# A change to a kernel

A Trainium2 kernel in raw Bass. Each change is traced through the code before it is run; then its result is given, and at the end why.

## The inputs

From the reference program:

~~~python
kernel_name = 'mk_macaron_d1_jaxref_r2_6da5e8'
~~~

The reference program's inputs, by name, type and shape:

~~~text
L0_attn_x: float32 [8, 1024, 512]
L0_attn_Wq: float32 [512, 512]
L0_attn_bq: float32 [512]
L0_attn_Wk: float32 [512, 512]
L0_attn_bk: float32 [512]
L0_attn_Wv: float32 [512, 512]
L0_attn_bv: float32 [512]
L0_attn_Wo: float32 [512, 512]
L0_attn_bo: float32 [512]
L0_ffn_w_router: float32 [512, 32]
L0_ffn_w_gate: float32 [32, 512, 512]
L0_ffn_w_up: float32 [32, 512, 512]
L0_ffn_w_down: float32 [32, 512, 512]
~~~

## The kernel

This version passes the check below. Parts that the changes do not touch are left out, as marked.

~~~python
import concourse.bass as bass
from concourse import mybir
from contextlib import ExitStack
F32 = mybir.dt.float32
F32R = mybir.dt.float32r
BF16 = mybir.dt.bfloat16
I32 = mybir.dt.int32
U32 = mybir.dt.uint32
ALU = mybir.AluOpType
ACT = mybir.ActivationFunctionType
AX = mybir.AxisListType
P = 128
B, L, D = 8, 1024, 512
T = B * L
# ... lines 15 to 23 stand in the diff
KF = F // P
TJ = 4
GROUP = TJ * P
NG = T // GROUP
EPS = 1e-5
BANK = 512
def past(count):
    return max(count, 0) if isinstance(count, int) else count
def work_out(eng, *counts):
    for count in counts:
        if not isinstance(count, int):
            eng.compute_val(count)
def rounds(eng, n, body):
    assert n % 2 == 0 and n >= 4
    body(0, 0)
    body(0, 1)
    if n > 4:
        with eng.Fori(1, n // 2 - 1) as i:
            body(i, 0)
            body(i, 1)
    body(n // 2 - 1, 0)
    body(n // 2 - 1, 1)
def after_first(i, par):
    return not isinstance(i, int) or 2 * i + par > 0
def rounds_ahead(eng, n, body):
    def pair(i, more=True):
        body(i, 0, (i, 1), (i + 1, 0) if more else None)
        body(i, 1, (i + 1, 0) if more else None, (i + 1, 1) if more else None)
# ... lines 52 to 55 left out
def rounds_deep(eng, n, body):
    def pair(i, left=2):
        rs = [(i + k // 2, k % 2) if k // 2 <= left else None for k in range(6)]
        body(i, 0, rs[0:5])
        body(i, 1, rs[1:6])
# ... lines 61 to 65 left out
def rounds_by(depth, eng, n, body):
    assert n % depth == 0 and n >= 2 * depth
    for b in range(depth):
        body(0, b, depth)
    with eng.Fori(1, n // depth - 1) as i:
        for b in range(depth):
            body(i, b, depth)
    for b in range(depth):
        body(n // depth - 1, b, depth - 1 - b)
def rounds_out(depth, n, body):
    assert n % depth == 0
    for p in range(n):
        body(p // depth, p % depth, min(n - 1 - p, depth))
class Chain:
    def __init__(self, sem, steps):
        self.sem, self.steps = sem, steps
# ... lines 82 to 89 left out
class Space:
    def __init__(self, nc, name):
        self.nc, self.name, self.ctx, self.sems = nc, name, ExitStack(), []
    def sb(self, name, shape, dt=F32):
        return self.ctx.enter_context(self.nc.sbuf_tensor(f"{self.name}_{name}", shape, dt))
    def ps(self, name, shape, dt=F32):
        return self.ctx.enter_context(self.nc.psum_tensor(f"{self.name}_{name}", shape, dt))
    def bank(self, name, n):
        return self.ps(name, [P, BANK])[:, 0:n]
    def sem(self, name):
        self.sems.append(self.ctx.enter_context(self.nc.semaphore(f"{self.name}_{name}")))
        return self.sems[-1]
    def pair(self, make, name, *a):
        return [make(f"{name}_{i}", *a) for i in range(2)]
    def clear(self):
        nums = sorted(s.num for s in self.sems)
        lo = nums[0]
        for a, b in zip(nums, nums[1:] + [None]):
            if b != a + 1:
                self.nc.all_engine_barrier(sems_to_clear=range(lo, a + 1))
                lo = b
# ... lines 111 to 113 left out
def matmul3(nc, out, lhs, rhs, start, stop):
    nc.tensor.matmul(out, lhs[0], rhs[0], start=start, stop=False)
    nc.tensor.matmul(out, lhs[0], rhs[1], start=False, stop=False)
    return nc.tensor.matmul(out, lhs[1], rhs[0], start=False, stop=stop)
def tiles(ap):
    return ap.rearrange("(j p) n -> p j n", p=P)
def route(nc, name, moved, x_in, wr, cst, base_out, table, attn=None):
    S = Space(nc, name)
    sb, ps, sem = S.sb, S.ps, S.sem
    with S.ctx:
        ident = sb("ident", [P, P])
# ... lines 125 to 127 left out
        iota = sb("iota", [P, E])
        tokf = sb("tokf", [P, TJ])
        wr_sb = sb("wr", [P, KD, E])
        unset = sb("unset", [P, NOSLOT // P, META], I32)
        eps = sb("eps", [P, 1])
        run = sb("run", [P, E], BF16)
        x = S.pair(sb, "x", [P, TJ, D])
        xn = S.pair(sb, "xn", [P, TJ, D])
        base = S.pair(sb, "base", [P, TJ, D])
# ... lines 137 to 147 left out
        shifted = sb("shifted", [P, TJ, E])
        ex = sb("ex", [P, TJ, E])
# ... lines 150 to 161 left out
        tp = S.pair(ps, "tp", [P, KD, P])
        logits = S.bank("logits", TJ * E).rearrange("p (j e) -> p j e", e=E)
        posp = S.bank("posp", TJ * E).rearrange("p (j e) -> p j e", e=E)
        s_const = sem("s_const")
# ... lines 166 to 179 left out
        s_tp = sem("s_tp")
# ... lines 181 to 216 left out
        met = (s_const, 16 * n_const)
# ... lines 218 to 223 left out
        def _(sp):
            if attn:
                sp.dma_start(sums[:, :], sums_in).then_inc(s_sums, 16)
            sp.dma_start(ident[:, :], cst["ident"]).then_inc(s_const, 16)
            sp.dma_start(trif[:, :], cst["tri"]).then_inc(s_const, 16)
            sp.dma_start(iota[:, :], cst["iota"]).then_inc(s_const, 16)
            sp.dma_start(tokf[:, :], cst["tok"]).then_inc(s_const, 16)
            sp.dma_start(wr_sb[:, :, :], wr.rearrange("(k p) e -> p k e", p=P)).then_inc(s_const, 16)
            if attn:
                sp.dma_start(bo_sb[:, :], bo.rearrange("(o n) -> o n", o=1).broadcast_to([P, D])).then_inc(s_const, 16)
                sp.dma_start(wraw[:, :, :], woT.rearrange("(k p) n -> p k n", p=P)).then_inc(s_const, 16)
# ... lines 235 to 237 left out
            def load(i, par):
                sp.wait_ge(s_xn, past(TJ * (2 * i + par - 1)))
                sp.wait_ge(s_base, past(TJ * (2 * i + par - 1)))
                sp.dma_start(x[par][:, :, :], x_ap(x_in, i, par)).then_inc(s_x[par], 16)
            def load_ao(i, par):
                sp.wait_ge(s_ao_lo, past(2 * i + par - 1))
# ... lines 244 to 253 left out
            def step(i, par, ahead):
# ... lines 255 to 284 left out
        def _(pool):
# ... lines 286 to 299 left out
            def scatter(r, par):
# ... lines 301 to 303 left out
                for j in range(TJ):
                    nc.gpsimd.indirect_dma_start(
                        out=table[0:NOSLOT, :], out_offset=bass.IndirectOffsetOnAxis(ap=slot_i[par][:, j:j + 1], axis=0),
                        in_=pay[par][:, j, :], in_offset=None,
                        bounds_check=NOSLOT - 1, oob_is_err=False).then_inc(s_scat[par], 16)
            def step(i, par, ahead):
# ... lines 310 to 325 left out
        def _(act):
# ... lines 327 to 353 left out
            def step(i, par, ahead):
# ... lines 355 to 378 left out
        def _(dve):
# ... lines 380 to 382 left out
            dve.wait_ge(s_const, 16 * n_const)
            dve.wait_ge(s_memset, 5)
            nc.vector.tensor_copy(tri[:, :], trif[:, :]).then_inc(s_setup, 1)
            if attn:
                nc.vector.tensor_copy(wo[0][:, :, :], wraw[:, :, :]).then_inc(s_wo, 1)
                dve.wait_ge(s_wo, 1)
                nc.vector.tensor_tensor(out=wo[1][:, :, :], in0=wraw[:, :, :], in1=wo[0][:, :, :].bitcast(F32),
                                        op=ALU.subtract).then_inc(s_wo, 1)
            def bias(i, par):
                dve.wait_ge(s_x[par], 16 * (i + 1))
                nc.vector.tensor_tensor(out=x[par][:, :, :], in0=x[par][:, :, :],
                                        in1=bo_sb[:, :].unsqueeze(1).broadcast_to([P, TJ, D]),
                                        op=ALU.add).then_inc(s_xb, 1)
            def measure(i, par, js):
# ... lines 397 to 400 left out
                for j in js:
                    n = TJ * r + j
                    if attn:
                        dve.wait_ge(s_op, n + 1)
                        nc.vector.tensor_tensor(out=x[par][:, j, :], in0=x[par][:, j, :], in1=op[j][:, :],
                                                op=ALU.add).then_inc(s_x2, 1)
                        dve.wait_ge(s_x2, n + 1)
                    dve.wait_ge(s_mv, past(n - 1))
                    nc.vector.bn_stats(stats[j % 2][:, :], x[par][:, j, :]).then_inc(s_stats, 1)
                    work_out(dve, n + 1, r, TJ * r)
                    dve.wait_ge(*met)
# ... lines 412 to 415 left out
            def normalise(i, par):
                r = 2 * i + par
                dve.wait_ge(s_std, r + 1)
                dve.wait_ge(s_mv, TJ * (r + 1))
                nc.vector.reciprocal(rstd[:, :], std[:, :]).then_inc(s_rstd, 1)
                nc.vector.tensor_scalar(stdh[:, :], std[:, :], 0.5, None, ALU.add).then_inc(s_stdh, 1)
                dve.wait_ge(s_rstd, r + 1)
                dve.wait_ge(s_tp, past(TJ * r - TJ))
                for j in range(TJ):
                    nc.vector.tensor_scalar(xn[par][:, j, :], x[par][:, j, :], mv[:, j, 0:1], rstd[:, j:j + 1],
                                            ALU.subtract, ALU.mult).then_inc(s_xn, 1)
                dve.wait_ge(s_stdh, r + 1)
                dve.wait_ge(s_base, past(TJ * (r - 1)))
                nc.vector.tensor_scalar(grow[par][:, :], rstd[:, :], 0.5, 1.0, ALU.mult, ALU.add).then_inc(s_lin, 1)
                nc.vector.scalar_tensor_tensor(shift[par][:, :], mv[:, :, 0], -0.5, rstd[:, :],
                                               ALU.mult, ALU.mult).then_inc(s_lin, 1)
                nc.vector.tensor_copy(hold[par][:, :, 0], mv[:, :, 0]).then_inc(s_hold, 1)
                nc.vector.reciprocal(hold[par][:, :, 1], stdh[:, :]).then_inc(s_hold, 1)
            def choose(i, par):
                r = 2 * i + par
                work_out(dve, TJ * (r + 1))
                dve.wait_ge(*met)
# ... lines 438 to 441 left out
                dve.wait_ge(*met)
# ... lines 443 to 445 left out
                nc.vector.tensor_tensor(out=shifted[:, :, :], in0=logits[:, :, :],
                                        in1=top[:, :, 0:1].broadcast_to([P, TJ, E]),
                                        op=ALU.subtract).then_inc(s_shifted, 1)
# ... lines 449 to 453 left out
                nc.vector.tensor_tensor(out=onehot[:, :, :], in0=iota[:, :].unsqueeze(1).broadcast_to([P, TJ, E]),
                                        in1=idxf[:, :].unsqueeze(2).broadcast_to([P, TJ, E]),
                                        op=ALU.is_equal).then_inc(s_onehot, 1)
            def gates(i, par):
                r = 2 * i + par
                dve.wait_ge(s_exp, r + 1)
                pick.link(nc.vector.tensor_reduce(out=den[:, :], in_=ex[:, :, :], axis=AX.X, op=ALU.add))
                pick.link(nc.vector.reciprocal(gate[:, :], den[:, :]))
                dve.wait_ge(s_onehot, r + 1)
                pick.link(nc.vector.tensor_reduce(out=seen[:, :], in_=onehot[:, :, :].rearrange("p j e -> p e j"),
                                                  axis=AX.X, op=ALU.add))
            def slots(i, par):
                r = 2 * i + par
                dve.wait_ge(s_pos, r + 1)
                nc.vector.tensor_tensor(out=run[:, :], in0=run[:, :], in1=seen[:, :], op=ALU.add).then_inc(s_run, 1)
                place.start(dve, r)
                place.link(nc.vector.tensor_tensor(out=picked[:, :, :], in0=posp[:, :, :], in1=onehot[:, :, :],
                                                   op=ALU.mult))
                place.link(nc.vector.tensor_reduce(out=pos[:, :], in_=picked[:, :, :], axis=AX.X, op=ALU.add))
                place.link(nc.vector.tensor_scalar(ok[:, :], pos[:, :], float(C), None, ALU.is_le))
                place.link(nc.vector.scalar_tensor_tensor(slot[:, :], idxf[:, :], float(CP), pos[:, :],
                                                          ALU.mult, ALU.add))
                place.link(nc.vector.scalar_tensor_tensor(slot2[:, :], slot[:, :], -1.0 - NOSLOT, ok[:, :],
                                                          ALU.add, ALU.mult))
                dve.wait_ge(s_scat[par], 16 * TJ * i)
                dve.wait_ge(s_hold, 2 * (r + 1))
                place.link(nc.vector.tensor_scalar(slot_i[par][:, :], slot2[:, :], float(NOSLOT), None, ALU.add))
                place.link(nc.vector.tensor_copy(pay[par][:, :, 0], tokf[:, :]))
                place.link(nc.vector.tensor_scalar(tokf[:, :], tokf[:, :], float(GROUP), None, ALU.add))
                place.link(nc.vector.tensor_copy(pay[par][:, :, 2:4].bitcast(F32), hold[par][:, :, :]))
                nc.vector.scalar_tensor_tensor(pay[par][:, :, 1].bitcast(F32), gate[:, :], 0.5, ok[:, :],
                                               ALU.mult, ALU.mult).then_inc(s_slots, 1)
                work_out(dve, r + 1, r + 1)
                dve.wait_ge(*met)
                dve.wait_ge(s_slots, r + 1)
                dve.wait_ge(s_run, r + 1)
            def step(i, par, ahead):
                if attn and ahead[1]:
                    normalise(*ahead[1])
# ... lines 493 to 501 left out
                else:
# ... lines 503 to 508 left out
                    if ahead[2]:
                        normalise(*ahead[2])
            for par in range(2):
# ... lines 512 to 514 left out
                if not attn or par == 0:
                    normalise(0, par)
            rounds_deep(dve, NG, step)
        @block.tensor
        def _(pe):
            pe.wait_ge(s_const, 16 * n_const)
# ... lines 521 to 524 left out
            def project(i, par, j):
# ... lines 526 to 528 left out
                pe.wait_ge(s_x2, past(n - TJ + 1))
                for k in range(KD):
                    last = matmul3(nc, op[j][:, :], [a[:, k, j * P:(j + 1) * P] for a in ao[par]],
                                   [w[:, k, :] for w in wo], k == 0, k == KD - 1)
                last.then_inc(s_op, 1)
            def turn(i, par, j):
                n = TJ * (2 * i + par) + j
                pe.wait_ge(s_xn, n + 1)
                pe.wait_ge(s_xnT, past(n - 1))
                for k in range(KD):
                    last = nc.tensor.transpose(tp[j % 2][:, k, :], xn[par][:, j, k * P:(k + 1) * P], ident[:, :])
                last.then_inc(s_tp, 1)
            def products(i, par, j):
# ... lines 542 to 545 left out
                for k in range(KD):
                    last = nc.tensor.matmul(logits[:, j, :], xnT[j % 2][:, k, :], wr_sb[:, k, :],
                                            start=k == 0, stop=k == KD - 1)
                last.then_inc(s_logits, 1)
            def positions(i, par):
# ... lines 551 to 554 left out
                for j in range(TJ):
                    nc.tensor.matmul(posp[:, j, :], tri[:, :], onehot[:, j, :], start=True, stop=False)
                    for before in range(j):
                        nc.tensor.matmul(posp[:, j, :], ones[:, :], onehot[:, before, :], start=False, stop=False)
                    last = nc.tensor.matmul(posp[:, j, :], ones[:, :], run[:, :], start=False, stop=True)
                last.then_inc(s_pos, 1)
            def step(i, par, ahead):
                for j in range(TJ + 1):
                    if attn and ahead[2] and j < TJ:
                        project(*ahead[2], j)
                    if ahead[1] and j < TJ:
                        turn(*ahead[1], j)
                    if j == (1 if attn else 0):
                        positions(i, par)
                    if ahead[1] and j > 0:
                        products(*ahead[1], j - 1)
            if attn:
                for par in range(2):
                    for j in range(TJ):
                        project(0, par, j)
            for j in range(TJ + 1):
                if j < TJ:
                    turn(0, 0, j)
                if j > 0:
                    products(0, 0, j - 1)
            rounds_deep(pe, NG, step)
def experts(nc, name, moved, rows, table, wg, wu, wd, cst):
# ... lines 582 to 608 stand in the diff
        s_xh = sem("s_xh")
        s_xl = sem("s_xl")
        s_gu = sem("s_gu")
        s_sg = sem("s_sg")
        s_af = sem("s_af")
        s_ah = sem("s_ah")
        s_al = sem("s_al")
        s_y = sem("s_y")
        s_yc = sem("s_yc")
# ... lines 618 to 623 stand in the diff
            return DEPTH * i + b
        def turns(i, b):
# ... lines 626 to 680 stand in the diff
                scatter(i, b)
            gather(0, 0)
            gather(0, 1)
            rounds_by(DEPTH, pool, E, step)
            for b in range(DEPTH):
                pool.wait_ge(s_out[b], 16 * CT * (E // DEPTH))
        def hi_weight(act, w, i, b):
            e, par = number(i, b), b % 2
            act.wait_ge(s_raw[w][par], 16 * (turns(i, b) + 1))
            act.wait_ge(s_gu, past(KF * (e - 1)))
            act.wait_ge(s_y, past(CT * (e - 1)))
            nc.scalar.activation(split[w][par][0][:, :, :], raw[w][par][:, :, :], ACT.Copy).then_inc(s_hi, 1)
        def lo_weight(dve, w, i, b):
            e, par = number(i, b), b % 2
            dve.wait_ge(s_hi, 3 * e + w + 1)
            nc.vector.tensor_tensor(out=split[w][par][1][:, :, :], in0=raw[w][par][:, :, :],
# ... lines 697 to 707 stand in the diff
                for f in range(KF):
                    n = KF * e + f
                    act.wait_ge(s_gu, n + 1)
                    act.wait_ge(s_af, past(n - 1))
                    nc.scalar.activation(sg[f % 2][:, :], gp[f % 2][:, :], ACT.Silu).then_inc(s_sg, 1)
# ... lines 713 to 746 stand in the diff
                for f in range(KF):
# ... lines 748 to 805 stand in the diff
                n = CT * e + c
                if c == 0:
                    pe.wait_ge(s_lo, 3 * e + 3)
                pe.wait_ge(s_yc, past(n - 1))
                for f in range(KF):
# ... lines 811 to 832 stand in the diff
    S = Space(nc, name)
    sb, ps, sem = S.sb, S.ps, S.sem
    NB = 4
    NQ = 2 * KD
    NU = NQ // 2
    HALF = HD // 2
    with S.ctx:
        ident = sb("ident", [P, P])
        eps = sb("eps", [P, 1])
        cos = sb("cos", [P, L])
        sin = sb("sin", [P, L])
        w = [S.pair(sb, f"w{m}", [P, KD, D], F32R) for m in range(3)]
        wraw = [sb(f"wraw{m}", [P, KD, D]) for m in range(3)]
        bqk = [sb(f"b{m}", [P, KD]) for m in range(2)]
        bv = sb("bv", [P, D])
        x = S.pair(sb, "x", [P, TJ, D])
        xa = sb("xa", [P, TJ, D])
        stats = S.pair(sb, "stats", [P, 6])
        mv = sb("mv", [P, TJ, 2])
        std = sb("std", [P, TJ])
        rstd = sb("rstd", [P, TJ])
        xT = [S.pair(sb, f"xT{par}", [P, KD, GROUP], F32R) for par in range(2)]
        ac = S.pair(sb, "ac", [P, GROUP])
        as_ = S.pair(sb, "as", [P, GROUP])
        bc = S.pair(sb, "bc", [P, GROUP])
        bs = S.pair(sb, "bs", [P, GROUP])
        qh = [sb(f"qh{t}", [P, GROUP], F32R) for t in range(NB)]
        ql = [sb(f"ql{t}", [P, GROUP], F32R) for t in range(NB)]
        v = [sb(f"v{j}", [P, NH, HD]) for j in range(TJ)]
        tp = S.pair(ps, "tp", [P, KD, P])
        pp = [ps(f"pp{t}", [P, GROUP]) for t in range(NB)]
        vp = S.pair(ps, "vp", [P, D])
        s_ident = sem("s_ident")
        s_const = sem("s_const")
# ... lines 867 to 876 left out
        s_tp = sem("s_tp")
        s_xh = sem("s_xh")
        s_xl = sem("s_xl")
# ... lines 880 to 889 left out
        met = (s_ident, 16)
        N_CONST = 5
        ORDER = (0, 2, 1)
        def rows(ap, i, par):
            return tiles(ap[bass.ds((2 * i + par) * GROUP, GROUP), :])
        @block.sync
        def _(sp):
            def load(i, par):
                sp.wait_ge(s_xa, past(TJ * (2 * i + par - 1)))
                sp.dma_start(x[par][:, :, :], rows(x_in, i, par)).then_inc(s_x[par], 16)
            def store_q(i, par, t):
                sp.wait_ge(s_ql, NQ * (2 * i + par) + t + 1)
                out = (q_out, k_out)[t // KD]
                g, side = t % KD // 2, t % 2
                for part, s in ((0, qh), (1, ql)):
                    rows_of = out[part, bass.ds(i, 1), g * 2 * P:(g + 1) * 2 * P, par * GROUP:(par + 1) * GROUP].rearrange(
                        "o (h e d) q -> e (o h) d q", e=2, d=HALF)
                    sp.dma_start(rows_of[side], s[t % NB][:, :].bitcast(F32)).then_inc(s_q_stored[t % NB], 16)
            def store_v(i, par, j):
                sp.wait_ge(s_v, TJ * (2 * i + par) + j + 1)
                sp.dma_start(v_out[bass.ds(i, 1), :, par * GROUP + j * P:par * GROUP + (j + 1) * P, :].rearrange(
# ... lines 911 to 913 left out
            sp.dma_start(ident[:, :], cst["ident"]).then_inc(s_ident, 16)
            for m in ORDER:
                sp.dma_start(wraw[m][:, :, :], wT[m].rearrange("(k p) n -> p k n", p=P)).then_inc(s_wraw[m], 16)
            for m in range(2):
                sp.dma_start(bqk[m][:, :], bias[m]).then_inc(s_const, 16)
            for dst, src in ((cos, cst["cos"]), (sin, cst["sin"])):
                sp.dma_start(dst[:, :], src).then_inc(s_const, 16)
            sp.dma_start(bv[:, :], bias[2].rearrange("(o n) -> o n", o=1).broadcast_to([P, D])).then_inc(s_const, 16)
            load(0, 1)
            def step(i, par, nxt, far):
# ... lines 924 to 932 left out
            rounds_ahead(sp, NG, step)
            sp.wait_ge(s_const, 16 * N_CONST)
# ... lines 935 to 939 left out
        def _(pool):
            nc.gpsimd.memset(eps[:, :], EPS).then_inc(s_memset, 1)
            def turn(i, par, u):
                n = NU * (2 * i + par) + u
                pool.wait_ge(s_mul, 4 * n + 3)
                nc.gpsimd.tensor_tensor(out=ac[u % 2][:, :], in0=ac[u % 2][:, :], in1=bs[u % 2][:, :],
                                        op=ALU.subtract).then_inc(s_rot, 1)
                pool.wait_ge(s_mul, 4 * n + 4)
                nc.gpsimd.tensor_tensor(out=bc[u % 2][:, :], in0=bc[u % 2][:, :], in1=as_[u % 2][:, :],
                                        op=ALU.add).then_inc(s_rot, 1)
            def lo_q(i, par, t):
# ... lines 951 to 954 left out
                nc.gpsimd.tensor_tensor(out=ql[t % NB][:, :], in0=q[:, :], in1=qh[t % NB][:, :].bitcast(F32),
                                        op=ALU.subtract).then_inc(s_ql, 1)
            def step(i, par, nxt, far):
                for u in range(NU):
                    turn(i, par, u)
# ... lines 960 to 963 left out
        def _(act):
# ... lines 965 to 969 left out
            def hi_w(m):
                act.wait_ge(s_wraw[m], 16)
                nc.scalar.activation(w[m][0][:, :, :], wraw[m][:, :, :], ACT.Copy).then_inc(s_wh, 1)
            def hi_x(i, par, j):
                n = TJ * (2 * i + par) + j
                act.wait_ge(s_tp, n + 1)
                act.wait_ge(s_vp, past(TJ * (2 * i + par - 1)))
                nc.scalar.activation(xT[par][0][:, :, j * P:(j + 1) * P], tp[j % 2][:, :, :],
                                     ACT.Copy).then_inc(s_xh, 1)
            def hi_q(i, par, t):
# ... lines 980 to 983 left out
                nc.scalar.activation(qh[t % NB][:, :], q[:, :], ACT.Copy).then_inc(s_qh, 1)
            def step(i, par, nxt, far):
# ... lines 986 to 1001 left out
        def _(dve):
            dve.wait_ge(s_ident, 16)
            dve.wait_ge(s_memset, 1)
            def lo_w(m):
                dve.wait_ge(s_wh, ORDER.index(m) + 1)
                nc.vector.tensor_tensor(out=w[m][1][:, :, :], in0=wraw[m][:, :, :], in1=w[m][0][:, :, :].bitcast(F32),
                                        op=ALU.subtract).then_inc(s_w, 1)
            def measure(i, par, js):
                r = 2 * i + par
                dve.wait_ge(s_x[par], 16 * (i + 1))
                for j in js:
                    dve.wait_ge(s_mv, past(TJ * r + j - 1))
                    nc.vector.bn_stats(stats[j % 2][:, :], x[par][:, j, :]).then_inc(s_stats, 1)
                for j in js:
                    work_out(dve, TJ * r + j + 1, r, TJ * r)
                    dve.wait_ge(*met)
# ... lines 1018 to 1021 left out
            def normalise(i, par):
                r = 2 * i + par
                dve.wait_ge(s_std, r + 1)
                dve.wait_ge(s_mv, TJ * (r + 1))
                nc.vector.reciprocal(rstd[:, :], std[:, :]).then_inc(s_rstd, 1)
                dve.wait_ge(s_rstd, r + 1)
                dve.wait_ge(s_tp, TJ * r)
                for j in range(TJ):
                    nc.vector.tensor_scalar(xa[:, j, :], x[par][:, j, :], mv[:, j, 0:1], rstd[:, j:j + 1],
                                            ALU.subtract, ALU.mult).then_inc(s_xa, 1)
            def lo_x(i, par, j):
                n = TJ * (2 * i + par) + j
                dve.wait_ge(s_xh, n + 1)
                nc.vector.tensor_tensor(out=xT[par][1][:, :, j * P:(j + 1) * P], in0=tp[j % 2][:, :, :],
                                        in1=xT[par][0][:, :, j * P:(j + 1) * P].bitcast(F32),
                                        op=ALU.subtract).then_inc(s_xl, 1)
            def multiply(i, par, t):
# ... lines 1039 to 1042 left out
                if t % 2 == 0:
                    dve.wait_ge(s_ql, past(n - 2))
                for out, table in ((ac, cos), (as_, sin)) if t % 2 == 0 else ((bs, sin), (bc, cos)):
                    nc.vector.scalar_tensor_tensor(out[u % 2][:, :], pp[t % NB][:, :],
                                                   bqk[t // KD][:, t % KD:t % KD + 1], table[:, pos],
                                                   ALU.add, ALU.mult).then_inc(s_mul, 1)
# ... lines 1049 to 1055 left out
            def step(i, par, nxt, far):
# ... lines 1057 to 1082 left out
        def _(pe):
            pe.wait_ge(s_ident, 16)
            def turn(i, par, j):
                n = TJ * (2 * i + par) + j
                pe.wait_ge(s_xa, n + 1)
                pe.wait_ge(s_xl, past(n - 1))
                for k in range(KD):
                    last = nc.tensor.transpose(tp[j % 2][:, k, :], xa[:, j, k * P:(k + 1) * P], ident[:, :])
                last.then_inc(s_tp, 1)
            def project(i, par, t):
# ... lines 1093 to 1097 left out
                for k in range(KD):
                    last = matmul3(nc, pp[t % NB][:, :], [s[:, k, c * P:(c + 1) * P] for s in w[m]],
                                   [s[:, k, :] for s in xT[par]], k == 0, k == KD - 1)
                last.then_inc(s_pp, 1)
            def values(i, par, j):
# ... lines 1103 to 1106 left out
                for k in range(KD):
                    last = matmul3(nc, vp[j % 2][:, :], [s[:, k, j * P:(j + 1) * P] for s in xT[par]],
                                   [s[:, k, :] for s in w[2]], k == 0, k == KD - 1)
                last.then_inc(s_vp, 1)
            def step(i, par, nxt, far):
# ... lines 1112 to 1122 left out
def attention(nc, name, q_in, k_in, v_in, cst, ao_out, sum_out):
    S = Space(nc, name)
    sb, ps, sem = S.sb, S.ps, S.sem
    NP = B * NH // 2
    KT = L // P
    HALF = L // 2
# ... lines 1129 to 1131 left out
    DEPTH = 4
    RING = 4
# ... lines 1134 to 1137 left out
    with S.ctx:
        ident = sb("ident", [P, P])
# ... lines 1140 to 1154 left out
        s_const = sem("s_const")
# ... lines 1156 to 1177 left out
        def ahead(i, b, k):
            return i + (b + k) // DEPTH, (b + k) % DEPTH
        @block.sync
        def _(sp):
            sp.dma_start(ident[:, :], cst["ident"]).then_inc(s_const, 16)
            def load(i, b):
# ... lines 1184 to 1192 left out
                for c in range(2):
                    rows = slice(2 * c * HD, 2 * (c + 1) * HD)
# ... lines 1195 to 1210 left out
            def step(i, b, left):
# ... lines 1212 to 1223 left out
        def _(pool):
# ... lines 1225 to 1230 left out
            def add(p, g, h):
# ... lines 1232 to 1235 left out
            def step(i, b, left):
# ... lines 1237 to 1241 left out
        def _(act):
# ... lines 1243 to 1262 left out
            def step(i, b, left):
                p = DEPTH * i + b
                last = None
                if i + b > 0:
                    k = DEPTH // 2 * i + b // 2 if b % 2 else DEPTH // 2 * i + b // 2 - 1
                    last = p - 1, (b + 1) % 2, k
# ... lines 1269 to 1283 left out
        def _(dve):
            dve.wait_ge(s_const, 16)
            dve.wait_ge(s_memset, 3 + DEPTH)
            def maxima(i, b, qt):
# ... lines 1288 to 1291 left out
                nc.vector.tensor_reduce(out=big[b % 2][:, :, qt, 0], in_=mx[:, :, :, :].rearrange("p h c k -> p h (c k)"),
                                        axis=AX.X, op=ALU.max).then_inc(s_max, 1)
# ... lines 1294 to 1297 left out
            def step(i, b, left):
# ... lines 1299 to 1313 left out
        def _(pe):
            pe.wait_ge(s_const, 16)
            pe.wait_ge(s_memset, 3 + DEPTH)
            def rough(i, b, qt):
# ... lines 1318 to 1321 left out
                for c in range(2):
                    for h in range(2):
                        rows = slice((2 * c + h) * HD, (2 * c + h + 1) * HD)
                        last = nc.tensor.matmul(mx[:, h, c, :], mq[b][rows, qt * P:(qt + 1) * P], mk[b][rows, :],
                                                start=True, stop=True)
                last.then_inc(s_mx, 1)
            def row(i, b):
# ... lines 1329 to 1331 left out
                for t in range(KT // 2):
                    for h in range(2):
                        for c in range(2):
                            last = nc.tensor.matmul(zp[tile(h, c), t * P:(t + 1) * P], big[b % 2][:, h, c * (KT // 2) + t, :],
# ... lines 1336 to 1344 left out
            def products(p, b, kt):
# ... lines 1346 to 1348 left out
                for h in range(2):
                    for c in range(2):
                        last = nc.tensor.matmul(op[tile(h, c), :], v[b][:, kt, h, :], pr[h][kt % RING][:, half(c)],
                                                start=kt == 0, stop=kt == KT - 1)
                last.then_inc(s_v, 1)
            def totals(p, g, left):
# ... lines 1355 to 1359 left out
                for h in range(2):
                    for c in range(2):
                        last = nc.tensor.matmul(zp[tile(h, c), :], ones[:, :], pairsum[h][g % 2][:, half(c)],
                                                start=g == 0, stop=g == NG2 - 1)
                last.then_inc(s_z, 1)
            def step(i, b, left):
                p = DEPTH * i + b
                nxt = ahead(i, b, 1)
# ... lines 1368 to 1403 left out
def macaron(nc, x, wq, bq, wk, bk, wv, bv, wo, bo, w_router, w_gate, w_up, w_down,
            c_ident, c_tri, c_iota, c_tok, c_cos, c_sin, out):
    cst = {"ident": c_ident, "tri": c_tri, "iota": c_iota, "tok": c_tok, "cos": c_cos, "sin": c_sin}
    def dram(name, shape, dt=F32):
        return nc.dram_tensor(name, shape, dt, kind="Internal").ap()
    table = [dram(f"table{n}", [NOSLOT, META], I32) for n in range(2)]
# ... lines 1410 to 1443 left out
    def w(name, turned=False):
# ... lines 1445 to 1469 left out
~~~

## The check

Each version is built for the chip and then run in the instruction-level simulator with its race detector on. The run must end, and the outputs must be finite and agree with the reference within bounds. A version can fail by a data race, a semaphore race, a deadlock, NaN or inf, wrong values, a read of memory that it has not written, or a refusal by the build. The simulator fills memory that was never written with NaN and refuses most reads of bytes that still belong to an earlier tile.

## Change 1, to the kernel above

~~~diff
--- before.py
+++ after.py
@@ -15,9 +15,7 @@
 NH, HD = 16, 32
 E, F = 32, 512
 C = (5 * T + 4 * E - 1) // (4 * E)
-CT = (C + P - 1) // P
-CW = 4 * (-(-C // (4 * CT)))
-CP = CT * CW
+CP = C
 NOSLOT = E * CP
 META = 4
 KD = D // P
@@ -582,27 +580,37 @@
     S = Space(nc, name)
     sb, ps, sem = S.sb, S.ps, S.sem
     DEPTH = 4
+    FULL = C // P
+    REST = C - FULL * P
+    HALF = D // 2
+    XW = FULL * D + HALF
+    CT = FULL + 1
+    KH = KD // 2
     with S.ctx:
         ident = sb("ident", [P, P])
+        side = sb("side", [P, 1])
         raw = [S.pair(sb, f"raw{w}", [P, KD, F]) for w in range(3)]
         split = [[S.pair(sb, f"w{w}_{par}", [P, KD, F], F32R) for par in range(2)] for w in range(3)]
-        meta = [sb(f"meta{b}", [CW, CT, META], I32) for b in range(DEPTH)]
-        xg = [sb(f"xg{b}", [CW, CT, D]) for b in range(DEPTH)]
-        xn = sb("xn", [CW, CT, D])
-        xT = S.pair(sb, "xT", [P, KD, CP], F32R)
-        sg = S.pair(sb, "sg", [P, CP])
-        af = S.pair(sb, "af", [P, CP])
-        aT = S.pair(sb, "aT", [P, KF, CP], F32R)
-        tp = S.pair(S.bank, "tp", CP)
-        gp = S.pair(S.bank, "gp", CP)
-        up = S.pair(S.bank, "up", CP)
-        yp = S.pair(ps, "yp", [CW, D])
+        meta = [sb(f"meta{b}", [P, CT, META], I32) for b in range(DEPTH)]
+        half_i = [sb(f"half_i{b}", [P, 1], I32) for b in range(DEPTH)]
+        xg = [sb(f"xg{b}", [P, XW]) for b in range(DEPTH)]
+        xn = sb("xn", [P, XW])
+        xT = S.pair(sb, "xT", [P, 2, KH, C], F32R)
+        sg = S.pair(sb, "sg", [P, C])
+        af = sb("af", [P, KF, C])
+        aT = S.pair(sb, "aT", [P, KF, FULL * P], F32R)
+        tp = ps("tp", [P, 2, BANK])
+        gp = S.pair(S.bank, "gp", C)
+        up = S.pair(S.bank, "up", C)
+        yp = S.pair(ps, "yp", [P, D])
         s_const = sem("s_const")
+        s_side = sem("s_side")
         s_blank = sem("s_blank")
         s_raw = [S.pair(sem, f"s_raw{w}") for w in range(3)]
         s_hi = sem("s_hi")
         s_lo = sem("s_lo")
         s_meta = [sem(f"s_meta{b}") for b in range(DEPTH)]
+        s_half = sem("s_half")
         s_xg, s_out = moved[0:DEPTH], moved[DEPTH:2 * DEPTH]
         s_xn = sem("s_xn")
         s_tp = sem("s_tp")
@@ -618,6 +626,8 @@
         block = S.block()
         met = (s_const, 16)
         weights = [wg, wu, wd]
+        half_rows = rows.rearrange("t (h n) -> (t h) n", h=2)
+        N_META = 3
         def ahead(i, b, k):
             return i + (b + k) // DEPTH, (b + k) % DEPTH
         def number(i, b):
@@ -626,55 +636,85 @@
             return DEPTH // 2 * i + b // 2
         def w_ap(w, e):
             return weights[w][bass.ds(e, 1), :, :].rearrange("o (k p) f -> p (o k) f", p=P)
+        def piece(t, c):
+            return t[:, c * D:(c + 1) * D] if c < FULL else t[:, FULL * D:XW]
+        def chunks(t, m, lo, hi):
+            return t[:, :, m, lo:hi]
+        def turned(m, rest):
+            if rest:
+                return tp[:, 0, FULL * P:(FULL + 1) * P].rearrange("p (h t) -> p h t", h=2)
+            return tp[:, :, 0:FULL * P]
         @block.sync
         def _(sp):
-            sp.dma_start(ident[:, :], cst["ident"]).then_inc(s_const, 16)
-            def load_raw(i, b):
+            def load_raw(i, b, ws):
                 e, par = number(i, b), b % 2
-                for w in range(3):
+                for w in ws:
                     sp.wait_ge(s_hi, past(3 * (e - 2) + w + 1))
                     sp.wait_ge(s_lo, past(3 * (e - 2) + w + 1))
+                    if w == 2:
+                        sp.wait_ge(s_y, past(CT * (e - 1)))
                     sp.dma_start(raw[w][par][:, :, :], w_ap(w, e)).then_inc(s_raw[w][par], 16)
             def load_meta(i, b):
                 sp.wait_ge(s_out[b], 16 * CT * i)
-                sp.dma_start(meta[b][:, :, :], table[bass.ds(number(i, b) * CP, CP), :].rearrange(
-                    "(p c) o -> p c o", p=CW)).then_inc(s_meta[b], 16)
+                e = number(i, b)
+                sp.dma_start(meta[b][:, 0:FULL, :], table[bass.ds(e * CP, FULL * P), :].rearrange(
+                    "(p c) o -> p c o", p=P)).then_inc(s_meta[b], 16)
+                for h in range(2):
+                    sp.dma_start(meta[b][h * REST:(h + 1) * REST, FULL, :],
+                                 table[bass.ds(e * CP + FULL * P, REST), :]).then_inc(s_meta[b], 16)
             def step(i, b, left):
                 if left >= 2:
-                    load_raw(*ahead(i, b, 2))
+                    load_raw(*ahead(i, b, 2), range(3))
                 if left >= 3:
                     load_meta(*ahead(i, b, 3))
-            for b in range(3):
+            load_meta(0, 0)
+            load_raw(0, 0, (0,))
+            sp.dma_start(ident[:, :], cst["ident"]).then_inc(s_const, 16)
+            load_raw(0, 0, (1,))
+            for b in (1, 2):
                 load_meta(0, b)
-            load_raw(0, 0)
-            load_raw(0, 1)
+            sp.wait_ge(s_xg[0], 16 * CT)
+            load_raw(0, 0, (2,))
+            load_raw(0, 1, range(3))
             rounds_by(DEPTH, sp, E, step)
         @block.gpsimd
         def _(pool):
-            for b in range(DEPTH):
-                nc.gpsimd.memset(xg[b][:, :, :], 0.0).then_inc(s_blank, 1)
-            pool.wait_ge(*met)
-            pool.wait_ge(s_blank, DEPTH)
+            for h in range(2):
+                nc.gpsimd.memset(side[h * REST:(h + 1) * REST, :], float(h)).then_inc(s_side, 1)
+            pool.wait_ge(s_side, 2)
             def gather(i, b):
-                work_out(pool, 16 * (i + 1), 16 * CT * i)
+                e = number(i, b)
+                work_out(pool, 16 * N_META * (i + 1), e + 1, 16 * CT * i)
                 pool.wait_ge(*met)
-                pool.wait_ge(s_meta[b], 16 * (i + 1))
+                pool.wait_ge(s_meta[b], 16 * N_META * (i + 1))
                 pool.wait_ge(s_out[b], 16 * CT * i)
-                for c in range(CT):
+                pool.wait_ge(s_blank, b + 1)
+                nc.gpsimd.tensor_scalar(half_i[b][:, :], meta[b][:, FULL, 0:1], 2.0, side[:, 0:1],
+                                        ALU.mult, ALU.add).then_inc(s_half, 1)
+                for c in range(FULL):
                     nc.gpsimd.indirect_dma_start(
-                        out=xg[b][:, c, :], out_offset=None, in_=rows,
+                        out=piece(xg[b], c), out_offset=None, in_=rows,
                         in_offset=bass.IndirectOffsetOnAxis(ap=meta[b][:, c, 0:1], axis=0),
                         bounds_check=T - 1, oob_is_err=False).then_inc(s_xg[b], 16)
+                pool.wait_ge(s_half, e + 1)
+                nc.gpsimd.indirect_dma_start(
+                    out=piece(xg[b], FULL), out_offset=None, in_=half_rows,
+                    in_offset=bass.IndirectOffsetOnAxis(ap=half_i[b][:, 0:1], axis=0),
+                    bounds_check=2 * T - 1, oob_is_err=False).then_inc(s_xg[b], 16)
             def scatter(i, b):
                 e = number(i, b)
                 work_out(pool, CT * (e + 1))
                 pool.wait_ge(*met)
                 pool.wait_ge(s_yc, CT * (e + 1))
-                for c in range(CT):
+                for c in range(FULL):
                     nc.gpsimd.indirect_dma_start(
                         out=rows, out_offset=bass.IndirectOffsetOnAxis(ap=meta[b][:, c, 0:1], axis=0),
-                        in_=xg[b][:, c, :], in_offset=None,
+                        in_=piece(xg[b], c), in_offset=None,
                         bounds_check=T - 1, oob_is_err=False).then_inc(s_out[b], 16)
+                nc.gpsimd.indirect_dma_start(
+                    out=half_rows, out_offset=bass.IndirectOffsetOnAxis(ap=half_i[b][:, 0:1], axis=0),
+                    in_=piece(xg[b], FULL), in_offset=None,
+                    bounds_check=2 * T - 1, oob_is_err=False).then_inc(s_out[b], 16)
             def step(i, b, left):
                 if left >= 2:
                     gather(*ahead(i, b, 2))
@@ -697,11 +737,12 @@
                                     in1=split[w][par][0][:, :, :].bitcast(F32), op=ALU.subtract).then_inc(s_lo, 1)
         @block.scalar
         def _(act):
-            def hi_x(i, b, k):
+            def hi_x(i, b, m):
                 e = number(i, b)
-                act.wait_ge(s_tp, KD * e + k + 1)
+                act.wait_ge(s_tp, KH * e + m + 1)
                 act.wait_ge(s_gu, KF * e)
-                nc.scalar.activation(xT[0][:, k, :], tp[k % 2][:, :], ACT.Copy).then_inc(s_xh, 1)
+                nc.scalar.activation(chunks(xT[0], m, 0, FULL * P), turned(m, False), ACT.Copy).then_inc(s_xh, 1)
+                nc.scalar.activation(chunks(xT[0], m, FULL * P, C), turned(m, True), ACT.Copy).then_inc(s_xh, 1)
             def step(i, b, left):
                 e = number(i, b)
                 nxt = ahead(i, b, 1)
@@ -713,34 +754,41 @@
                     if left and f < 2:
                         hi_weight(act, f, *nxt)
                 if left:
-                    for k in range(KD):
-                        hi_x(*nxt, k)
+                    for m in range(KH):
+                        hi_x(*nxt, m)
                     hi_weight(act, 2, *nxt)
-            for w in range(3):
-                hi_weight(act, w, 0, 0)
-            for k in range(KD):
-                hi_x(0, 0, k)
+            hi_weight(act, 0, 0, 0)
+            hi_weight(act, 1, 0, 0)
+            for m in range(KH):
+                hi_x(0, 0, m)
+            hi_weight(act, 2, 0, 0)
             rounds_by(DEPTH, act, E, step)
         @block.vector
         def _(dve):
+            for b in range(DEPTH):
+                nc.vector.memset(xg[b][:, :], 0.0).then_inc(s_blank, 1)
             def normalise(i, b):
                 e = number(i, b)
                 dve.wait_ge(s_xg[b], 16 * CT * (i + 1))
-                dve.wait_ge(s_tp, KD * e)
+                dve.wait_ge(s_tp, KH * e)
                 for c in range(CT):
-                    nc.vector.tensor_scalar(xn[:, c, :], xg[b][:, c, :], meta[b][:, c, 2:3].bitcast(F32),
+                    nc.vector.tensor_scalar(piece(xn, c), piece(xg[b], c), meta[b][:, c, 2:3].bitcast(F32),
                                             meta[b][:, c, 3:4].bitcast(F32),
                                             ALU.subtract, ALU.mult).then_inc(s_xn, 1)
-            def lo_x(i, b, k):
+            def lo_x(i, b, m):
                 e = number(i, b)
-                dve.wait_ge(s_xh, KD * e + k + 1)
-                nc.vector.tensor_tensor(out=xT[1][:, k, :], in0=tp[k % 2][:, :],
-                                        in1=xT[0][:, k, :].bitcast(F32), op=ALU.subtract).then_inc(s_xl, 1)
+                for rest in range(2):
+                    lo, hi = (FULL * P, C) if rest else (0, FULL * P)
+                    dve.wait_ge(s_xh, KD * e + 2 * m + rest + 1)
+                    nc.vector.tensor_tensor(out=chunks(xT[1], m, lo, hi), in0=turned(m, rest),
+                                            in1=chunks(xT[0], m, lo, hi).bitcast(F32),
+                                            op=ALU.subtract).then_inc(s_xl, 1)
             def add_y(i, b, c):
                 e = number(i, b)
                 dve.wait_ge(s_y, CT * e + c + 1)
-                nc.vector.scalar_tensor_tensor(xg[b][:, c, :], yp[c % 2][:, :], meta[b][:, c, 1:2].bitcast(F32),
-                                               xg[b][:, c, :], ALU.mult, ALU.add).then_inc(s_yc, 1)
+                nc.vector.scalar_tensor_tensor(piece(xg[b], c), yp[c % 2][:, 0:D if c < FULL else HALF],
+                                               meta[b][:, c, 1:2].bitcast(F32),
+                                               piece(xg[b], c), ALU.mult, ALU.add).then_inc(s_yc, 1)
             def step(i, b, left):
                 e = number(i, b)
                 nxt = ahead(i, b, 1)
@@ -748,58 +796,67 @@
                     n = KF * e + f
                     dve.wait_ge(s_sg, n + 1)
                     dve.wait_ge(s_al, past(n - 1))
-                    nc.vector.tensor_tensor(out=af[f % 2][:, :], in0=up[f % 2][:, :], in1=sg[f % 2][:, :],
+                    dve.wait_ge(s_y, CT * e)
+                    nc.vector.tensor_tensor(out=af[:, f, :], in0=up[f % 2][:, :], in1=sg[f % 2][:, :],
                                             op=ALU.mult).then_inc(s_af, 1)
                     dve.wait_ge(s_af, n + 1)
-                    dve.wait_ge(s_y, CT * e)
-                    nc.vector.tensor_copy(aT[0][:, f, :], af[f % 2][:, :]).then_inc(s_ah, 1)
+                    nc.vector.tensor_copy(aT[0][:, f, :], af[:, f, 0:FULL * P]).then_inc(s_ah, 1)
                     dve.wait_ge(s_ah, n + 1)
-                    nc.vector.tensor_tensor(out=aT[1][:, f, :], in0=af[f % 2][:, :],
+                    nc.vector.tensor_tensor(out=aT[1][:, f, :], in0=af[:, f, 0:FULL * P],
                                             in1=aT[0][:, f, :].bitcast(F32), op=ALU.subtract).then_inc(s_al, 1)
-                    if left and f < 2:
-                        lo_weight(dve, f, *nxt)
+                    if left and f == 0:
+                        lo_weight(dve, 0, *nxt)
+                    if left and f == 1:
+                        normalise(*nxt)
                     if left and f == 2:
-                        normalise(*nxt)
+                        lo_weight(dve, 1, *nxt)
                 if left:
                     lo_x(*nxt, 0)
+                add_y(i, b, 0)
+                if left:
                     lo_x(*nxt, 1)
-                for c in range(CT):
+                for c in range(1, CT):
                     add_y(i, b, c)
-                    if left and c + 2 < KD:
-                        lo_x(*nxt, c + 2)
                 if left:
                     lo_weight(dve, 2, *nxt)
+            lo_weight(dve, 0, 0, 0)
             normalise(0, 0)
-            for w in range(3):
-                lo_weight(dve, w, 0, 0)
-            for k in range(KD):
-                lo_x(0, 0, k)
+            lo_weight(dve, 1, 0, 0)
+            for m in range(KH):
+                lo_x(0, 0, m)
+            lo_weight(dve, 2, 0, 0)
             rounds_by(DEPTH, dve, E, step)
         @block.tensor
         def _(pe):
             pe.wait_ge(s_const, 16)
-            def turn(i, b, k):
+            def turn(i, b, m):
                 e = number(i, b)
                 pe.wait_ge(s_xn, CT * (e + 1))
-                pe.wait_ge(s_xl, past(KD * e + k - 1))
-                for c in range(CT):
-                    last = nc.tensor.transpose(tp[k % 2][:, c * CW:(c + 1) * CW],
-                                               xn[:, c, k * P:(k + 1) * P],
-                                               ident[0:CW, 0:CW])
-                last.then_inc(s_tp, 1)
+                pe.wait_ge(s_xl, KD * e + 2 * m)
+                for h in range(2):
+                    k = KH * h + m
+                    for c in range(FULL):
+                        nc.tensor.transpose(tp[:, h, c * P:(c + 1) * P],
+                                            xn[:, c * D + k * P:c * D + (k + 1) * P], ident[:, :])
+                nc.tensor.transpose(tp[:, 0, FULL * P:(FULL + 1) * P],
+                                    xn[:, FULL * D + m * P:FULL * D + (m + 1) * P], ident[:, :]).then_inc(s_tp, 1)
             def gate_up(i, b):
                 e, par = number(i, b), b % 2
-                pe.wait_ge(s_lo, 3 * e + 2)
                 for f in range(KF):
                     n = KF * e + f
                     pe.wait_ge(s_af, past(n - 1))
                     for w, out in ((0, gp), (1, up)):
-                        for k in range(KD):
+                        if f == 0:
+                            pe.wait_ge(s_lo, 3 * e + w + 1)
+                        for m in range(KH):
                             if f == 0 and w == 0:
-                                pe.wait_ge(s_xl, KD * e + k + 1)
-                            last = matmul3(nc, out[f % 2][:, :],
-                                           [s[:, k, f * P:(f + 1) * P] for s in split[w][par]],
-                                           [s[:, k, :] for s in xT], k == 0, k == KD - 1)
+                                pe.wait_ge(s_xl, KD * e + 2 * m + 2)
+                            for h in range(2):
+                                k = KH * h + m
+                                last = matmul3(nc, out[f % 2][:, :],
+                                               [s[:, k, f * P:(f + 1) * P] for s in split[w][par]],
+                                               [s[:, h, m, :] for s in xT],
+                                               (m, h) == (0, 0), (m, h) == (KH - 1, 1))
                     last.then_inc(s_gu, 1)
             def down(i, b, c):
                 e, par = number(i, b), b % 2
@@ -811,22 +868,32 @@
                     if c == 0:
                         pe.wait_ge(s_al, KF * e + f + 1)
                     last = matmul3(nc, yp[c % 2][:, :],
-                                   [a[:, f, c * CW:(c + 1) * CW] for a in aT],
+                                   [a[:, f, c * P:(c + 1) * P] for a in aT],
                                    [s[:, f, :] for s in split[2][par]], f == 0, f == KF - 1)
+                last.then_inc(s_y, 1)
+            def down_rest(i, b):
+                e, par = number(i, b), b % 2
+                pe.wait_ge(s_af, KF * (e + 1))
+                pe.wait_ge(s_yc, CT * e + FULL - 1)
+                for f in range(KF):
+                    for h in range(2):
+                        last = nc.tensor.matmul(yp[FULL % 2][h * REST:(h + 1) * REST, 0:HALF],
+                                                af[:, f, FULL * P:C], raw[2][par][:, f, h * HALF:(h + 1) * HALF],
+                                                start=f == 0, stop=f == KF - 1)
                 last.then_inc(s_y, 1)
             def step(i, b, left):
                 nxt = ahead(i, b, 1)
                 if left:
                     turn(*nxt, 0)
+                down(i, b, 0)
+                if left:
                     turn(*nxt, 1)
-                for c in range(CT):
-                    down(i, b, c)
-                    if left and c + 2 < KD:
-                        turn(*nxt, c + 2)
+                down(i, b, 1)
+                down_rest(i, b)
                 if left:
                     gate_up(*nxt)
-            for k in range(KD):
-                turn(0, 0, k)
+            for m in range(KH):
+                turn(0, 0, m)
             gate_up(0, 0)
             rounds_by(DEPTH, pe, E, step)
 def qkv(nc, name, x_in, wT, bias, cst, q_out, k_out, v_out):
~~~

### Trace

1. Hunks in order.
- Constants: C = (40960+127)//128 = 320; CP goes from 324 to 320; NOSLOT = 10240.
- Buffers: FULL=2, REST=64, HALF=256, XW=1280, CT=3, KH=2. New `side`, `half_i`; `meta` [128,3,4]; `xg`, `xn` [128,1280]; `af` [128,4,320]; `aT` 256 wide; `tp` one [128,2,512] tensor; new `s_side`, `s_half`.
- Helpers `half_rows`, `piece`, `chunks`, `turned`; N_META=3.
- SP: `load_raw` gains an `s_y` wait for w=2; `load_meta` has three DMAs; new prologue.
- Pool: `side` memsets, `half_i`, half-row gather and scatter; `xg` memsets removed.
- ACT: `hi_x` is two copies per m.
- DVE: `xg` memsets, `lo_x` in two parts, `add_y`, `af` per f, new order.
- PE: `turn` per m, `gate_up`, new `down_rest`.

2. Constants and space. `unset` is [P, NOSLOT//P, META]: 10240/128 = 80, whole. In `route`, slot = idx·320 + pos − 1 with pos ≤ 320, at most 10239, below NOSLOT. PSUM: tp 2 banks, gp 2, up 2, yp 2, eight in all. SBUF per partition: raw 49152, split 98304, xg 20480, xn 5120, xT 10240, sg 2560, af 5120, aT 8192, ident 512, small tensors about 220: near 199900 bytes, well under 208 KiB.

3. `meta`. Three DMAs each add 16, and gather waits `16 * N_META * (i + 1)` = 48 on trip 0, the full count. Column 2 gets the same 64 table rows on partitions 0-63 and 64-127, so all of `meta[b]` is written. Reload waits `s_out[b] >= 48·i`, three scatters a use; those follow `s_yc`, so the DVE reads of the old meta are done.

4. `half_i`. Written as 2·tok + side, after `pool.wait_ge(s_side, 2)` and the `s_meta` wait. The half gather waits `s_half >= e + 1`; gathers run for e = 0, 1, 2, … in order, one increment each. Overwrite waits `s_out[b] >= 48·i`, which includes the half scatter that read it. For tok ≤ 8191 the value is at most 16383, exact in fp32. The fill value of unset table rows is in left-out lines; an out-of-range token t ≥ T gives 2t > 2T−1 and is skipped by `bounds_check`. Whether the builder accepts an int32 `tensor_scalar` with an fp32 pointer scalar on GpSimd, the Trainium skill does not say; all operands are SBUF starting at partition 0.

5. `xg` blanking. Are the DVE memsets ordered before the gathers? `pool.wait_ge(s_blank, b + 1)`, and DVE increments in order b = 0..3 with no wait ahead of them. Skipped rows therefore hold 0 or older finite data.

6. `tp`, now single. `turn(e,m)` writes bank h columns 0:256 and bank 0 columns 256:384. It waits `s_xl >= 4e + 2m`. `lo_x` adds 2 per m: turn(0,0) waits 0, turn(0,1) waits 2, turn(1,0) waits 4, turn(31,1) waits 126, always every earlier DVE read. Each DVE read followed an `s_xh` wait, so the ACT reads are done too.

7. ACT against DVE in bank 0. `hi_x` issues two copies: the first reads `tp[:, :, 0:256]` and brings `s_xh` to 4e+2m+1, the second reads `tp[:, 0, 256:384]` and brings it to 4e+2m+2. `lo_x` with rest=0 waits `dve.wait_ge(s_xh, KD * e + 2 * m + rest + 1)`, which is 4e+2m+1, then reads `turned(m, False)`, banks 0 and 1, all partitions. Is that read ordered with ACT's second copy? The second copy has no wait in front of it; it follows the first on the ACT queue. DVE waits only for the first. For e=0, m=0: DVE waits `s_xh >= 1`, reads bank 0 columns 0:256 while ACT reads bank 0 columns 256:384. No semaphore joins them in either direction. The Trainium skill, page "PSUM — Partial Sum Buffer", states that two engines in one bank and quadrant at once collide, read against read included and at disjoint columns too. In the passing code one copy per k preceded the DVE read, so they never overlapped. Here the two accesses are an unordered bank conflict, present in the prologue and on every trip.

8. Layout. The rest transpose takes partitions (h,t) and 128 columns m of half h, giving columns (h,t); the copy puts them in `xT[:, h, m, 256:320]`, chunk k = 2h+m, the same k that `gate_up` uses for the weights. Full tokens: row p·2+c sits at column c·128+p, and `down` returns the same order. `gate_up` waits `s_xl >= 4e+2m+2`, both parts of m.

9. `xT` and `xn` overwrite. `hi_x` waits `s_gu >= 4e`, all of gate_up(e−1); `lo_x` follows it through `s_xh`. `normalise(e)` waits `s_tp >= 2e`, both turns of e−1.

10. `down_rest`. Reads `af` after `s_af >= 4(e+1)`; the next write of `af` waits `s_y >= 3e` for that later expert, which counts down_rest of the one before. Reads `raw[2][par]`: loaded, as `s_lo >= 3e+3` in down(c=0) follows `s_hi` and `s_raw`; the reload for e+2 waits `s_y >= 3(e+1)`, down_rest(e). Writes yp[0] after `s_yc >= 3e+1`, add_y(e,0). down(e+1,0) waits `s_yc >= 3e+2` only, while add_y(e,2) is 3e+3: but it also waits `s_lo >= 3(e+1)+3`, and lo_weight 2 comes after add_y(e,2) on the DVE queue, which the same page calls strict FIFO. The two groups with `start=f == 0` use partitions 0-63 and 64-127, different quadrants, independent per that page.

11. Progress. Prologue: SP waits `s_xg[0] >= 48` after meta 0 is issued; gather(0,0) needs `ident`, meta and blanking, all issued earlier. `s_hi` and `s_lo` keep the order w = 0, 1, 2. Step e: turn(e+1,0) needs normalise at f=1; lo_x 0 needs hi_x after the Silus; add_y 0 needs down 0, which needs lo_weight 2 of the previous step; turn 1 needs lo_x 0; hi_weight 2 for e+1 needs `s_y >= 3e` and the raw load, itself waiting `s_y >= 3e`. SP's load for e+2, w=2 waits down_rest(e), which needs nothing later from SP. No cycle forms.

12. Weighing. Counts, layout, space and progress close. One fault stands: ACT's second `hi_x` copy and DVE's first `lo_x` read share PSUM bank 0 with nothing ordering them, first at expert 0, m=0. Build acceptance of the `half_i` instruction stays open and would come earlier, but no printed line shows a refusal. The forecast is a data race as a PSUM bank conflict, provided the detector counts a read against a read.

Verdict before the run: it fails with a data race (chance of passing: 36 in 100).

### Result

The version failed with a data race.

~~~text
PsumBankConflict: PSUM bank conflict (core 0): DVE READ(e1_tp) and the earlier Activation READ(e1_tp) both use PSUM bank 0, partitions 0-31, and nothing orders them: the earlier instruction is Activation instruction #164 and engine DVE is only synchronized with Activation instructions through #163.
Prior Instruction I-2794 : ACT Activation out=[dt.float32r@e1_xT_0_set+256:[[1280, 128], [640, 2], [1, 64]]] in=[dt.float32@e1_tp_set+256:[[1024, 128], [1, 128]], 0, 1, 0] func=ActivationFunctionType.Copy  update:S[e1_s_xh]++1
Current Instruction I-3304 : DVE TensorTensor wait:S[e1_s_xh]>=1 out=[dt.float32r@e1_xT_1_set:[[1280, 128], [640, 2], [1, 256]]] in=[dt.float32@e1_tp_set:[[1024, 128], [512, 2], [1, 256]], dt.float32@e1_xT_0_set:[[1280, 128], [640, 2], [1, 256]]] op=AluOpType.subtract  update:S[e1_s_xl]++1
~~~

## Trying a fix

Step 7 already found this: Activation #164 is the second `hi_x` copy (I-2794), DVE's `lo_x` read (I-3304) waits `s_xh>=1`, so only #163 is covered, in bank 0. Both `lo_x` parts must wait for both copies, 4e+2m+2.

~~~diff
--- before.py
+++ after.py
@@ -780,5 +780,5 @@
                 for rest in range(2):
                     lo, hi = (FULL * P, C) if rest else (0, FULL * P)
-                    dve.wait_ge(s_xh, KD * e + 2 * m + rest + 1)
+                    dve.wait_ge(s_xh, KD * e + 2 * m + 2)
                     nc.vector.tensor_tensor(out=chunks(xT[1], m, lo, hi), in0=turned(m, rest),
                                             in1=chunks(xT[0], m, lo, hi).bitcast(F32),
~~~

ACT issues both copies without needing DVE, so the higher count adds no cycle. The next ACT reads of `tp` follow the next `turn`, which waits `s_xl >= 4e + 2m` and hence both DVE reads, so the reverse order holds too. Counts and space are unchanged. DVE reached `lo_x`, so the first half gather ran. The remaining risk is a fault hidden later: `down_rest`, the half-row scatter, or the left-out fill value doubled in `half_i`. Chance of passing: 82 in 100.

The patched version passed the check.

The run confirms that waiting for 4e+2m+2 in both parts of `lo_x` clears the conflict and exposes no second fault in `down_rest`, the half-row scatter or `half_i`; the patched version was not run on a chip. It cures the fault. It gives up the overlap of the first subtraction with ACT's second copy, which bank 0 forbids. The split copies, the half rows and the increments all stay; only the count awaited by the first part of `lo_x` changes, since the second part already waited for 4e+2m+2.

## Why change 1 failed

The deciding rule is in the Trainium skill, "PSUM — Partial Sum Buffer": two engines in one bank and quadrant at once collide, read against read and at disjoint columns included. Before the change one copy per k read the bank, and `lo_x` waited for that copy. A chip would be harmed when the reads overlap: that page reports status 1004 and mostly wrong data for colliding readers (not run on a chip).

The trace in hindsight. The forecast before the first run was right, and step 7 decided it. Two doubts are settled: the detector counts a read against a read, the proviso of step 12, and the build accepts the `half_i` `tensor_scalar` of step 4, since the run reached the simulator. Step 4 left the fill value of unset table rows to left-out lines and said so; the patched version passed with it. Step 10 closed the `yp[0]` reuse through the DVE queue order, and the passing run reported nothing against it.

To carry over. When one PSUM evacuation is split into several instructions that each increment a semaphore, check that each access by another engine is ordered, in one direction or the other, against every one of those instructions that touches the same bank and quadrant, not only the one that produces its data; disjoint columns and read against read give no protection. Here the later count puts the DVE read after both copies; a wait that held the second copy until that read was done would also order the pair.
